# A change to a kernel

A Trainium2 kernel in raw Bass. Each change is traced through the code before it is run; then its result is given, and at the end why.

## The inputs

From the reference program:

~~~python
kernel_name = 'mk_cond_seq_d2_seqx_r4_692fa3'
~~~

The reference program's inputs, by name, type and shape:

~~~text
x: float32 [16, 256, 256]
cond_1024: float32 [16, 256]
mask_BxS_bk1: bool [16, 256]
L0_cond_g1: float32 [256]
L0_cond_g2: float32 [256]
L0_cond_w_qkv: float32 [256, 768]
L0_cond_b_qkv: float32 [768]
L0_cond_w_ao: float32 [256, 256]
L0_cond_b_ao: float32 [256]
L0_cond_w_fc: float32 [256, 2048]
L0_cond_b_fc: float32 [2048]
L0_cond_w_fo: float32 [1024, 256]
L0_cond_b_fo: float32 [256]
L0_cond_w_t1: float32 [256, 512]
L0_cond_b_t1: float32 [512]
L0_cond_w_t2: float32 [256, 1024]
L0_cond_b_t2: float32 [1024]
L1_cond_qkv_w: float32 [768, 256]
L1_cond_qkv_b: float32 [768]
L1_cond_proj_w: float32 [256, 256]
L1_cond_proj_b: float32 [256]
L1_cond_fc1_w: float32 [1024, 256]
L1_cond_fc1_b: float32 [1024]
L1_cond_fc2_w: float32 [256, 1024]
L1_cond_fc2_b: float32 [256]
L1_cond_ada_w: float32 [1536, 256]
L1_cond_ada_b: float32 [1536]
~~~

## The kernel

This version passes the check below. Parts that the changes do not touch are left out, as marked.

~~~python
from contextlib import ExitStack
import numpy as np
import concourse.bass as bass
from concourse import mybir
F32 = mybir.dt.float32
F16 = mybir.dt.float16
U8 = mybir.dt.uint8
ALU = mybir.AluOpType
ACT = mybir.ActivationFunctionType
AX = mybir.AxisListType
P = 128
SEQS, TOK, D, HEADS = 16, 256, 256, 16
HD = D // HEADS
TT = TOK // P
KT = D // P
HID = 4 * D
HT = HID // P
PAIRS = HEADS // 2
ROWS = 64
PARTS = ROWS // HD
MAX_SLOT, MASK_SLOT = 3 * HD, 3 * HD + 2
MAX_UNIT = 64.0
MASK_UNIT = 63232.0
EPS = (float(np.finfo(np.float32).eps), 1e-6)
# ... lines 25 to 43 stand in the diff
        steps += [("hid", HT - 1)]
    else:
        n = HT // 2
        for m in range(n + 2):
# ... lines 48 to 87 stand in the diff
    with ctx:
        def sb(name, shape, dt=F32):
            return ctx.enter_context(nc.sbuf_tensor(name, shape, dt))
# ... lines 91 to 93 left out
        def sem(name):
            if name not in sems:
                sems[name] = ctx.enter_context(nc.semaphore(name))
            return sems[name]
        weights = {}
        chunks = []
        for name, kts, n in (("qkv0", KT, 3 * D), ("ao0", KT, D), ("fc0", KT, 2 * HID), ("fo0", HT, D),
                             ("qkv1", KT, 3 * D), ("ao1", KT, D), ("fc1", KT, HID), ("fo1", HT, D)):
            hi, lo = sb(f"w_{name}_hi", [P, kts, n], F16), sb(f"w_{name}_lo", [P, kts, n], F16)
            weights[name] = (hi, lo)
            src = a[name].rearrange("(k p) n -> p k n", p=P)
            step = max(1, 2048 // n)
# ... lines 106 to 112 stand in the diff
            return 0.5 if chunks[n][0] in ("fo0", "fo1") else 1.0
        def staged(n):
            k, c = chunks[n][2].shape[1:]
            return stage[n % STAGES][:, 0:k * c].rearrange("p (k n) -> p k n", k=k)
        id32, id16 = sb("id32", [P, P]), sb("id16", [P, P], F16)
        consts = sb("consts", [P, 4, TT])
        b_row = sb("b_row", [P, 8 * D])
        b_qkv = (b_row[:, 0:3 * D], b_row[:, 5 * D:8 * D])
# ... lines 121 to 128 left out
        probs = sb("probs", [P, PRING, KT, TOK])
# ... lines 130 to 132 left out
        w_t1 = flat_probs[:, KT * 6 * D:KT * 8 * D].rearrange("p (k n) -> p k n", k=KT)
        w_t2 = [r[:].rearrange("p t c -> p (t c)") for r in (rope_c, rope_s)]
        t1 = sb("t1", [P, 4, SEQS])
        t1_tanh, t1_act = sb("t1_tanh", [P, 2, SEQS]), sb("t1_act", [P, 2, SEQS])
# ... lines 137 to 154 stand in the diff
            rs[s] = sb(f"rs_{s}", [P, 7, TT])
            xn[s] = sb(f"xn_{s}", [P, TT, D])
# ... lines 157 to 176 stand in the diff
        pS = [bank("pS0"), bank("pS1")]
        pX = [bank("pX0"), bank("pX1")]
# ... lines 179 to 184 stand in the diff
            return ap.rearrange("p a b -> p (a b)")
        def over_tiles(ap):
            return ap.unsqueeze(1).to_broadcast([P, TT, ap.shape[-1]])
        class Chain:
            def __init__(self, eng, name, before=0):
                self.eng, self.sem, self.n = eng, sem(name), before
            def link(self, ins):
                ins.then_inc(self.sem, 1)
# ... lines 193 to 200 stand in the diff
            with eng.Fori(2, SEQS - 1) as i:
                for step in iteration(i):
                    do(*step)
            for i in range(SEQS - 1, SEQS + 2):
                for step in iteration(i):
                    do(*step)
        def not_first(s):
            return not (type(s) is int and s == 0)
        def not_last(s):
            return not (type(s) is int and s == SEQS - 1)
# ... lines 211 to 214 left out
        def _(sp):
            sp.dma_start(cond[:], a["cond"].rearrange("(k p) s -> p k s", p=P)).then_inc(sem("cond_in"), 16)
            sp.dma_start(b_col[:], a["b_col"]).then_inc(sem("cols_in"), 16)
            sp.dma_start(w_t1, a["t1"].rearrange("(k p) n -> p k n", p=P)).then_inc(sem("t1_in"), 16)
            for k in range(KT):
                sp.dma_start(w_t2[k], a["t2"][k * P:(k + 1) * P, :]).then_inc(sem("t2_in"), 16)
            sp.dma_start(mask8[:], a["mask"]).then_inc(sem("mask_in"), 16)
            sp.dma_start(gate_b[:], a["gate_b"]).then_inc(sem("gate_b_in"), 16)
            sp.dma_start(w_ada, a["ada"].rearrange("(k p) n -> p k n", p=P)).then_inc(sem("ada_in"), 16)
            sp.dma_start(x0[:], a["x"][0].rearrange("(t p) d -> p t d", p=P)).then_inc(sem("x_in"), 16)
            for n in range(STAGES):
                sp.dma_start(staged(n), chunks[n][1]).then_inc(sem(f"stage{n}_in"), 16)
            sp.dma_start(b_row[:], a["b_row"]).then_inc(sem("rows_in"), 16)
            sp.dma_start(rope[:], a["rope"].rearrange("(t p) c -> p t c", p=P)).then_inc(sem("rope_in"), 16)
            def load_mod(stream, layer, s):
# ... lines 230 to 242 stand in the diff
            sp.dma_start(gates_dram, gates[:]).then_inc(sem("gates_out"), 16)
            sp.wait_ge(sem("mods_out"), 16)
            sp.wait_ge(sem("gates_out"), 16)
# ... lines 246 to 265 stand in the diff
        def _(pool):
            start = Chain(pool, "pool_start")
            start.link(pool.memset(id32[:], 0.0))
            start.link(pool.affine_select(out=id32[:], in_=id32[:], compare_op=ALU.not_equal, fill=1.0, base=0,
# ... lines 270 to 272 left out
            pool.tensor_copy(id16[:], id32[:]).then_inc(sem("ids_made"), 1)
            def rstd(s, layer, seq, job):
# ... lines 275 to 284 left out
                c.link(pool.tensor_tensor(r[:, 4], r[:, 3], r[:, 3], ALU.mult))
                c.link(pool.tensor_tensor(r[:, 5], r[:, 4], r[:, 2], ALU.mult))
                c.link(pool.tensor_tensor(r[:, 4], r[:, 5], consts[:, 0], ALU.mult))
# ... lines 288 to 302 stand in the diff
                    pool.wait_ge(sem("rope_in"), 16)
                for t in range(TT):
                    pool.wait_ge(sem("a_qk"), TT * job + t + 1)
                    x = qk32[:, t].rearrange("p (h c) -> p h c", c=HD)
                    cos = rope[:, t, 0:HD].unsqueeze(1).to_broadcast([P, 2 * HEADS, HD])
                    pool.tensor_tensor(rope_c[:, t].rearrange("p (h c) -> p h c", c=HD), x, cos,
                                       ALU.mult).then_inc(sem("a0_rope"), 1)
                    xp = qk32[:, t].rearrange("p (h i two) -> p h i two", i=HD // 2, two=2)
                    sp_ = rope_s[:, t].rearrange("p (h i two) -> p h i two", i=HD // 2, two=2)
                    for e in range(2):
                        sin = rope[:, t, HD + 8 * e:HD + 8 * e + 8].unsqueeze(1).to_broadcast(
                            [P, 2 * HEADS, HD // 2])
                        pool.tensor_tensor(sp_[:, :, :, e], xp[:, :, :, 1 - e], sin,
                                           ALU.mult).then_inc(sem("a0_rope"), 1)
# ... lines 317 to 326 left out
        def _(act):
# ... lines 328 to 331 left out
            def split_weights(n):
                act.wait_ge(sem(f"stage{n % STAGES}_in"), 16 * (n // STAGES + 1))
                act.activation(chunks[n][2], staged(n), ACT.Copy, scale=halving(n)).then_inc(sem("w_hi"), 1)
            for n in range(last_chunk["ao0"]):
                split_weights(n)
            def modulate(s, layer, seq, job):
                act.wait_ge(sem(f"{s}_turned"), job + 1)
                act.wait_ge(sem(f"mod_{s}{layer}_in"), 16 * (seq + 1))
                m = mod[s, layer]
# ... lines 341 to 368 stand in the diff
                    if h >= PRING:
# ... lines 370 to 383 stand in the diff
                    act.wait_ge(sem("f0_fc"), HT * s + m + 1)
                    if m >= 2:
                        act.wait_ge(sem("f0_hid_lo"), HT * s + m - 1)
                    act.activation(act_work[:, m % 2, 0], pF[m % 2][:, TOK:2 * TOK], ACT.Tanh, scale=0.5,
                                   bias=half_bg[:, m:m + 1]).then_inc(sem("f0_gate"), 1)
                    act.activation(act_work[:, m % 2, 1], pF[m % 2][:, TOK:2 * TOK], ACT.Identity,
                                   bias=b_col[:, HT + m:HT + m + 1]).then_inc(sem("f0_gate"), 1)
                elif stream == "f" and kind == "fc":
# ... lines 392 to 395 left out
                    for j in range(2):
                        act.activation(xs1[:, m % 2, j], pF[m % 2][:, j * TOK:(j + 1) * TOK], ACT.Identity,
                                       bias=b_col[:, 16 + 2 * m + j:17 + 2 * m + j]).then_inc(sem("f1_xs"), 1)
# ... lines 399 to 405 left out
            walk(act, do)
        @block.vector
# ... lines 408 to 417 stand in the diff
            dve.tensor_tensor(cond_silu[:], cond_silu[:], cond[:], ALU.mult).then_inc(sem("cond_silu"), 1)
            dve.wait_ge(sem("cols_in"), 16)
            dve.tensor_scalar(half_bg[:], b_col[:, HT:2 * HT], 0.5, None, ALU.mult).then_inc(sem("half_bg"), 1)
            dve.wait_ge(sem("t1_mm"), 1)
            for m in range(4):
                dve.tensor_scalar(t1[:, m], pS[0][:, m * SEQS:(m + 1) * SEQS], b_col[:, 24 + m:25 + m], None,
                                  ALU.add).then_inc(sem("t1_made"), 1)
# ... lines 425 to 428 left out
            dve.tensor_tensor(t1_act[:], t1_act[:], t1[:, 0:2], ALU.mult).then_inc(sem("t1_act"), 1)
# ... lines 430 to 434 left out
            for m in range(12):
                dve.tensor_scalar(ada[:, m], pX[0][:, m * SEQS:(m + 1) * SEQS], b_col[:, 36 + m:37 + m], None,
                                  ALU.add).then_inc(sem("ada_made"), 1)
# ... lines 438 to 440 left out
            for k in range(KT):
                for st in range(2):
# ... lines 443 to 445 left out
                    c.link(dve.tensor_copy(mods[:, :, 4 * st + 2 + k], tp[:, 4 * st + k]))
                    c.link(dve.tensor_scalar(mods[:, :, 8 + 4 * st + k], ada[:, 6 * st + 2 + k], 1.0, None,
                                             ALU.add))
                    c.link(dve.tensor_copy(mods[:, :, 10 + 4 * st + k], ada[:, 6 * st + k]))
            dve.tensor_copy(mods[:, :, 16:18], mask8[:]).then_inc(sem("mods_made"), 1)
            dve.wait_ge(sem("gates_mm"), 1)
            dve.wait_ge(sem("gate_b_in"), 16)
            for st in range(2):
                c.link(dve.tensor_copy(gates[:, 2 * D * st:2 * D * st + D], pX[1][0:SEQS, D * st:D * st + D]))
                ins = dve.tensor_tensor(gates[:, 2 * D * st + D:2 * D * (st + 1)],
                                        gates[:, 2 * D * st:2 * D * st + D],
                                        gate_b[:, D * st:D * st + D], ALU.mult)
                if st == 0:
                    c.link(ins)
                else:
                    ins.then_inc(sem("gates_made"), 1)
            def split_weights(n):
                dve.wait_ge(sem("w_hi"), n + 1)
                dve.scalar_tensor_tensor(out=chunks[n][3], in0=staged(n), scalar=halving(n), in1=chunks[n][2],
                                         op0=ALU.mult, op1=ALU.subtract).then_inc(sem("w_split"), 1)
# ... lines 466 to 468 left out
            def stats(s, layer, seq, job):
                x = source[s, layer]
                if (s, layer) == ("a", 0):
                    dve.wait_ge(sem("x_in"), 16 * (seq + 1))
# ... lines 473 to 479 stand in the diff
                dve.memset(settled[:], 0.0)
                for t in range(TT):
                    dve.bn_aggr(mv[s][:, t], bn6[s][:, t]).then_inc(sem(f"{s}_moments"), 1)
            def norm(s, layer, seq, job):
                dve.wait_ge(sem(f"{s}_moments"), TT * (job + 1))
                dve.wait_ge(sem(f"{s}_rstd"), job + 1)
                for t in range(TT):
                    r = rs[s][:, 6, t:t + 1]
                    if layer == 0:
                        ins = dve.tensor_scalar(xn[s][:, t], source[s, layer][:, t], r, None, ALU.mult)
                    else:
                        ins = dve.tensor_scalar(xn[s][:, t], source[s, layer][:, t], mv[s][:, t, 0:1], r,
                                                ALU.subtract, ALU.mult)
                    ins.then_inc(sem(f"{s}_xn"), 1)
            def split(s, job):
                dve.wait_ge(sem(f"{s}_h32"), KT * (job + 1))
                dve.tensor_copy(hhi[s][:], h32[s][:]).then_inc(sem(f"{s}_hhi"), 1)
# ... lines 497 to 524 stand in the diff
                elif kind == "norm":
                    norm(stream, layer, s, job)
                elif kind == "split":
# ... lines 528 to 534 stand in the diff
                else:
# ... lines 536 to 549 stand in the diff
                    for t in range(TT):
                        if layer == 0:
                            dve.wait_ge(sem("a0_rope"), 3 * TT * s + 3 * (t + 1))
                            ins = dve.tensor_tensor(qkr[:, t], rope_c[:, t], rope_s[:, t], ALU.add)
                        else:
                            dve.wait_ge(sem("a_qk"), TT * job + t + 1)
                            dve.wait_ge(sem("valid_in"), 16 * (s + 1))
                            ins = dve.tensor_scalar(qkr[:, t], qk32[:, t], valid[:, t:t + 1], None, ALU.mult)
                        ins.then_inc(sem("a_qkr"), 1)
                elif kind == "slots":
                    dve.wait_ge(sem("a_v"), TT * (job + 1))
                    qs, ks = q_rows[:, :, :, MASK_SLOT], k_rows[:, :, :, MASK_SLOT]
                    dve.memset(q_rows[:, :, :, MAX_SLOT:MAX_SLOT + 2], 0.0).then_inc(sem("a_slots"), 1)
                    if layer == 0:
                        dve.memset(qs, 0.0).then_inc(sem("a_slots"), 1)
                        dve.memset(ks, 0.0).then_inc(sem("a_slots"), 1)
                    else:
                        v = valid[:].unsqueeze(2).to_broadcast([P, TT, HEADS])
                        dve.tensor_scalar(qs, v, MASK_UNIT, None, ALU.mult).then_inc(sem("a_slots"), 1)
                        dve.tensor_scalar(ks, v, MASK_UNIT, -MASK_UNIT, ALU.mult, ALU.add).then_inc(
# ... lines 570 to 584 left out
                elif kind == "score":
                    _, t, p = step
# ... lines 587 to 590 left out
                elif kind == "max":
# ... lines 592 to 596 left out
                    dve.tensor_scalar(hi, m, 1 / MAX_UNIT, None, ALU.mult).then_inc(sem("a_max_hi"), 1)
                    dve.wait_ge(sem("a_max_hi"), TT * job + t + 1)
# ... lines 599 to 617 stand in the diff
                if kind != "hid":
                    return
# ... lines 620 to 623 left out
                dve.scalar_tensor_tensor(out=work[:, 0], in0=work[:, 0], scalar=1.0, in1=work[:, 1], op0=ALU.add,
                                         op1=ALU.mult).then_inc(sem("f0_silu"), 1)
                dve.wait_ge(sem("f0_silu"), n)
                dve.scalar_tensor_tensor(out=work[:, 0], in0=pF[m % 2][:, 0:TOK], scalar=b_col[:, m:m + 1],
                                         in1=work[:, 0], op0=ALU.add, op1=ALU.mult).then_inc(sem("f0_hid"), 1)
# ... lines 629 to 655 left out
        def _(pe):
            def small(dst, w, x, n, arrived, signal):
                pe.wait_ge(sem(arrived), 16 * (KT if arrived == "t2_in" else 1))
                for m in range(n):
                    for k in range(KT):
                        ins = pe.matmul(dst[:, m * SEQS:(m + 1) * SEQS], w[k][:, m * P:(m + 1) * P], x[:, k],
# ... lines 662 to 671 left out
            for st in range(2):
                for k in range(KT):
                    ins = pe.transpose(pX[1][0:SEQS, D * st + P * k:D * st + P * (k + 1)],
                                       ada[:, 6 * st + 4 + k], id32[:])
            ins.then_inc(sem("gates_mm"), 1)
# ... lines 677 to 683 stand in the diff
                        ins = pe.transpose(turned[s][:, k * TOK + t * P:k * TOK + (t + 1) * P],
                                           xn[s][:, t, k * P:(k + 1) * P], id32[:])
                ins.then_inc(sem(f"{s}_turned"), 1)
            def three(dst, terms):
                todo = [(l, r) for lh, ll, rh, rl in terms for l, r in ((lh, rh), (lh, rl), (ll, rh))]
                for n, (l, r) in enumerate(todo):
                    ins = pe.matmul(dst, l, r, start=(n == 0), stop=(n == len(todo) - 1))
                return ins
            def weights_ready(name, s):
                if static_start(s):
                    pe.wait_ge(sem("w_split"), last_chunk[name])
            def by_tokens(dst, hi, lo, w, t, cols, kts=KT):
                wh, wl = weights[w]
                tok = slice(t * P, (t + 1) * P)
                return three(dst, [(hi[:, k, tok], lo[:, k, tok], wh[:, k, cols], wl[:, k, cols])
                                   for k in range(kts)])
            def by_features(dst, s, w, m):
                wh, wl = weights[w]
# ... lines 702 to 708 stand in the diff
                ins.then_inc(sem("a_rows_turned"), 1)
            def do(stream, step, layer, s, job):
                kind = step if type(step) in (str, int) else step[0]
                if stream == "w":
                    return
                if kind == "norm":
                    turn_normed(stream, job)
                elif kind == "qkv":
                    weights_ready(f"qkv{layer}", s)
# ... lines 718 to 741 stand in the diff
                    pe.wait_ge(sem("a_max_slots"), TT * job + t + 1)
                    turn_rows(q_rows, t, 4 + t)
                elif kind == "exp":
                    h = step[1]
# ... lines 746 to 756 stand in the diff
                    g = step[1]
                    pe.wait_ge(sem("a_exp"), HEADS * job + 4 * g + 4)
                    if g == 2:
                        pe.wait_ge(sem("a_oT"), 2 * job + 1)
                    for k in range(KT):
# ... lines 762 to 790 stand in the diff
                    if m == 0:
                        weights_ready(f"fc{layer}", s)
                        pe.wait_ge(sem("f_h"), job + 1)
                    if layer == 0:
# ... lines 795 to 797 left out
                        by_features(pF[m % 2][:, TOK:2 * TOK], "f", "fc0", HT + m).then_inc(sem("f0_fc"), 1)
                    else:
# ... lines 800 to 802 left out
                        by_features(pF[m % 2][:, TOK:2 * TOK], "f", "fc1", 2 * m + 1).then_inc(sem("f1_fc"), 1)
# ... lines 804 to 809 left out
                              HT).then_inc(sem("f_fo"), 1)
# ... lines 811 to 816 left out
def kernel(**inputs):
# ... lines 818 to 820 left out
    def rows(n, *names):
        row = np.concatenate([v[k] for k in names])
        return np.broadcast_to(row, (n, row.size))
    def cols(*names):
# ... lines 825 to 850 left out
~~~

## The check

Each version is built for the chip and then run in the instruction-level simulator with its race detector on. The run must end, and the outputs must be finite and agree with the reference within bounds. A version can fail by a data race, a semaphore race, a deadlock, NaN or inf, wrong values, a read of memory that it has not written, or a refusal by the build. The simulator fills memory that was never written with NaN and refuses most reads of bytes that still belong to an earlier tile.

## Change 1, to the kernel above

~~~diff
--- before.py
+++ after.py
@@ -25,19 +25,25 @@
 SCALE = HD ** -0.5
 GELU_C, GELU_A = float(np.sqrt(2.0 / np.pi)), 0.044715
 PRING = 8
-def attention_steps():
-    steps = ["stats", "norm", "split", "qkv", "rot", "slots", "turn"]
-    for t in range(TT):
-        steps += [("score", t, p) for p in range(PAIRS)] + [("max", t)]
+def spread(steps, begin, end):
+    return [(begin + (end - begin) * n / max(1, len(steps) - 1), s) for n, s in enumerate(steps)]
+def front_steps():
+    steps = [(0.0, "stats"), (0.07, "norm"), (0.12, "split"), (0.16, "qkv"), (0.22, "rot"), (0.27, "slots"),
+             (0.32, "turn")]
+    steps += spread([("score", 0, p) for p in range(PAIRS)] + [("max", 0)], 0.38, 0.67)
+    return steps + spread([("score", 1, p) for p in range(PAIRS)] + [("max", 1)], 0.68, 0.97)
+def back_steps():
+    steps = []
     for h in range(HEADS):
         steps.append(("exp", h))
         if h % 4 == 1 and h > 4:
             steps.append(("values", h // 4 - 1))
         if h == 10:
-            steps.append(("heads", 0))
-    return steps + [("values", 3), ("heads", 1), "on", "on_turn", "proj", "res"]
+            steps.append(("evict", 0))
+    steps = spread(steps + [("values", 3), ("evict", 1)], 0.0, 0.7)
+    return steps + [(0.74, "heads"), (0.78, "on"), (0.83, "on_turn"), (0.9, "proj"), (0.96, "res")]
 def ffn_steps(layer):
-    steps = ["stats", "norm", "split"]
+    steps = []
     if layer == 0:
         for m in range(HT):
             steps += [("fc", m)] + ([("hid", m - 1)] if m else [])
@@ -48,40 +54,29 @@
             steps += [("fc", m)] if m < n else []
             steps += [("arg", m - 1)] if 1 <= m <= n else []
             steps += [("hid", m - 2)] if m >= 2 else []
-    return steps + [("fo", 0), ("fo", 1), "res"]
-def merged(attention, ffn):
-    if not attention or not ffn:
-        return [("a", s) for s in attention] + [("f", s) for s in ffn]
-    out, k = [], 0
-    for n, s in enumerate(attention):
-        out.append(("a", s))
-        while k < len(ffn) and (k + 1) * len(attention) <= (n + 1) * len(ffn):
-            out.append(("f", ffn[k]))
-            k += 1
-    return out + [("f", s) for s in ffn[k:]]
+    steps = [(0.01, "stats"), (0.08, "norm"), (0.13, "split")] + spread(steps, 0.18, 0.84)
+    return steps + [(0.87, ("fo", 0)), (0.93, ("fo", 1)), (0.98, "res")]
 def job0(s):
     return 0 if type(s) is int and s == 0 else s * 2 - 1
 def job1(s):
     return 2 * SEQS - 1 if type(s) is int and s == SEQS - 1 else s * 2 + 2
-def iteration(i, first_weights=()):
+def iteration(u, first_weights=()):
     out = []
-    full = type(i) is not int
-    a0 = full or i < SEQS
-    f1 = full or 2 <= i
-    a1 = full or 1 <= i <= SEQS
-    f0 = full or i < SEQS
-    for slot, (has_a, la, sa, ja, has_f, lf, sf, jf) in enumerate((
-        (a0, 0, i, job0, f1, 1, i - 2, job1),
-        (a1, 1, i - 1, job1, f0, 0, i, job0),
+    for slot, jobs in enumerate((
+        (("b", 1, u - 2), ("a", 0, u), ("f", 0, u - 1)),
+        (("b", 0, u), ("a", 1, u - 1), ("f", 1, u - 2)),
     )):
-        steps = merged(attention_steps() if has_a else [], ffn_steps(lf) if has_f else [])
-        todo = list(first_weights[slot]) if first_weights else []
-        for n, (stream, step) in enumerate(steps):
-            if todo and n % 3 == 1:
-                out.append(("w", todo.pop(0), 0, 0, 0))
-            layer, s, j = (la, sa, ja) if stream == "a" else (lf, sf, jf)
-            out.append((stream, step, layer, s, j(s)))
-        out += [("w", k, 0, 0, 0) for k in todo]
+        placed = []
+        for stream, layer, s in jobs:
+            if type(u) is int and not 0 <= s < SEQS:
+                continue
+            steps = {"a": front_steps, "b": back_steps}[stream]() if stream != "f" else ffn_steps(layer)
+            job = (job1 if layer else job0)(s)
+            placed += [(at, (stream, step, layer, s, job)) for at, step in steps]
+        if first_weights:
+            placed += spread([("w", k, 0, 0, 0) for k in first_weights[slot]], 0.05, 0.9)
+        placed.sort(key=lambda x: x[0])
+        out += [x for _, x in placed]
     return out
 def build(nc, a, out):
     ctx = ExitStack()
@@ -106,7 +101,7 @@
             for k in range(0, kts, step):
                 e = min(k + step, kts)
                 chunks.append((name, src[:, k:e, :], hi[:, k:e, :], lo[:, k:e, :]))
-        STAGES = 3
+        STAGES = 2
         stage = [sb(f"stage{n}", [P, 2048]) for n in range(STAGES)]
         last_chunk = {name: n + 1 for n, (name, *_) in enumerate(chunks)}
         def halving(n):
@@ -137,18 +132,18 @@
         tp = sb("tp", [P, 8, SEQS])
         ada = sb("ada", [P, 12, SEQS])
         mask8, mods = sb("mask8", [P, SEQS, TT], U8), sb("mods", [P, SEQS, 18])
-        gate_b = sb("gate_b", [SEQS, 2 * D])
+        gate_b = sb("gate_bias", [SEQS, 2 * D])
         gates = sb("gates", [SEQS, 4 * D])
         mods_dram = nc.dram_tensor("mods_dram", (SEQS, P, 18), F32, kind="Internal").ap()
         gates_dram = nc.dram_tensor("gates_dram", (SEQS, 4 * D), F32, kind="Internal").ap()
         mod = {("a", 0): sb("mod_a0", [P, 4]), ("a", 1): sb("mod_a1", [P, 4]),
                ("f", 0): sb("mod_f0", [P, 4]), ("f", 1): sb("mod_f1", [P, 4])}
         valid = sb("valid", [P, TT])
-        gate = {"a": sb("gate_a", [P, 2, D]), "f": sb("gate_f", [P, 2, D])}
+        gate = {"b": sb("gate_b", [P, 2, D]), "f": sb("gate_f", [P, 2, D])}
         x0, x1, x2, x3, y = (sb(n, [P, TT, D]) for n in ("x0", "x1", "x2", "x3", "y"))
         source = {("a", 0): x0, ("f", 0): x1, ("a", 1): x2, ("f", 1): x3}
-        target = {("a", 0): x1, ("f", 0): x2, ("a", 1): x3, ("f", 1): y}
-        bn6, mv, rs, xn, h32, hhi, hlo, xb, gated = {}, {}, {}, {}, {}, {}, {}, {}, {}
+        target = {("b", 0): x1, ("f", 0): x2, ("b", 1): x3, ("f", 1): y}
+        bn6, mv, rs, xn, h32, hhi, hlo, xb = {}, {}, {}, {}, {}, {}, {}, {}
         for s in "af":
             bn6[s] = sb(f"bn6_{s}", [P, TT, 6])
             mv[s] = sb(f"mv_{s}", [P, TT, 2])
@@ -157,20 +152,25 @@
             h32[s] = sb(f"h32_{s}", [P, KT, TOK])
             hhi[s] = sb(f"hhi_{s}", [P, KT, TOK], F16)
             hlo[s] = sb(f"hlo_{s}", [P, KT, TOK], F16)
-            xb[s] = sb(f"xb_{s}", [P, TT, D])
-            gated[s] = xn[s]
+        for key in ("b", 0), ("b", 1), ("f", 0):
+            xb[key] = sb(f"xb_{key[0]}{key[1]}", [P, TT, D])
+        xb["f", 1] = xb["f", 0]
         settled = sb("settled", [P, 1])
         qk32 = sb("qk32", [P, TT, 2 * D])
         qkr = rope_c
         q_rows = sb("q_rows", [P, TT, HEADS, ROWS], F16)
         k_rows = sb("k_rows", [P, TT, HEADS, ROWS], F16)
-        qT = sb("qT", [P, PAIRS, TOK], F16)
-        kT = sb("kT", [P, PAIRS, 2, TOK], F16)
-        v_ones = sb("v_ones", [P, TT, HEADS, 2 * HD])
+        qT = [sb("qT", [P, PAIRS, TOK], F16)[:],
+              stage[1][:, 0:1024].bitcast(F16).rearrange("p (r t) -> p r t", r=PAIRS)]
+        kT = [sb("kT", [P, PAIRS, 2, TOK], F16)[:],
+              stage[0][:, :].bitcast(F16).rearrange("p (r e t) -> p r e t", r=PAIRS, e=2)]
+        v_ones = [sb("v_ones", [P, TT, HEADS, 2 * HD])[:],
+                  stage[1][:, 1024:2048].rearrange("p (t h c) -> p t h c", t=TT, h=HEADS)]
         neg_max = sb("neg_max", [P, TT, HEADS])
         oT = sb("oT", [P, 2, 2, TOK])
         den = sb("den", [P, TT, HEADS, 1])
         on = sb("on", [P, TT, D])
+        gated = {"b": on, "f": xn["f"]}
         ohi, olo = sb("ohi", [P, KT, TOK], F16), sb("olo", [P, KT, TOK], F16)
         xs1, act_work = sb("xs1", [P, 2, 2, TOK]), sb("act_work", [P, 2, 2, TOK])
         hid_hi, hid_lo = sb("hid_hi", [P, HT, TOK], F16), sb("hid_lo", [P, HT, TOK], F16)
@@ -179,6 +179,7 @@
         pV, pT = bank("pV"), bank("pT")
         pF = [bank("pF0"), bank("pF1")]
         turned = {"a": pT, "f": pF[0]}
+        rows_bank = [pS[0], pS[1], pT, pS[1], pT, pT]
         def tiles(ap, n=2):
             return ap.rearrange("p (t c) -> p t c", t=n)
         def flat(ap):
@@ -193,8 +194,8 @@
                 self.n = self.n + 1
                 self.eng.wait_ge(self.sem, self.n)
         def walk(eng, do, loop=True):
-            lw = [list(range(last_chunk["ao0"], last_chunk["fo0"])),
-                  list(range(last_chunk["fo0"], len(chunks)))]
+            lw = [list(range(last_chunk["ao0"], last_chunk["fc0"])),
+                  list(range(last_chunk["fc0"], len(chunks))) + ["end"]]
             for i in range(2):
                 for step in iteration(i, lw if i == 0 else ()):
                     do(*step)
@@ -230,13 +231,13 @@
                 col = 8 * layer + (4 if stream == "f" else 0)
                 sp.dma_start(mod[stream, layer][:], mods_dram[s, :, col:col + 4]).then_inc(
                     sem(f"mod_{stream}{layer}_in"), 16)
-                if layer:
-                    c = 0 if stream == "a" else 2 * D
-                    sp.dma_start(gate[stream][:].rearrange("p g d -> p (g d)"),
-                                 gates_dram[s, c:c + 2 * D].partition_broadcast(P)).then_inc(
-                                     sem(f"gate_{stream}_in"), 16)
-                    if stream == "a":
-                        sp.dma_start(valid[:], mods_dram[s, :, 16:18]).then_inc(sem("valid_in"), 16)
+                if (stream, layer) == ("a", 1):
+                    sp.dma_start(valid[:], mods_dram[s, :, 16:18]).then_inc(sem("valid_in"), 16)
+            def load_gate(stream, s):
+                c = 0 if stream == "b" else 2 * D
+                sp.dma_start(gate[stream][:].rearrange("p g d -> p (g d)"),
+                             gates_dram[s, c:c + 2 * D].partition_broadcast(P)).then_inc(
+                                 sem(f"gate_{stream}_in"), 16)
             sp.wait_ge(sem("mods_made"), 1)
             sp.dma_start(mods_dram.rearrange("s p c -> p s c"), mods[:]).then_inc(sem("mods_out"), 16)
             sp.wait_ge(sem("gates_made"), 1)
@@ -246,20 +247,29 @@
             for stream in "af":
                 for layer in range(2):
                     load_mod(stream, layer, 0)
+            load_gate("b", 0)
+            load_gate("f", 0)
             for n in range(STAGES, len(chunks)):
                 sp.wait_ge(sem("w_split"), n - STAGES + 1)
                 sp.dma_start(staged(n), chunks[n][1]).then_inc(sem(f"stage{n % STAGES}_in"), 16)
             def do(stream, step, layer, s, job):
-                if step != "res":
-                    return
-                sp.wait_ge(sem(f"{stream}_done"), job + 1)
-                if (stream, layer) == ("f", 1):
-                    sp.dma_start(out[s].rearrange("(t p) d -> p t d", p=P), y[:]).then_inc(sem("y_out"), 16)
-                if not_last(s):
-                    if (stream, layer) == ("a", 0):
-                        sp.dma_start(x0[:], a["x"][s + 1].rearrange("(t p) d -> p t d", p=P)).then_inc(
-                            sem("x_in"), 16)
-                    load_mod(stream, layer, s + 1)
+                if (stream, step) == ("a", ("max", 1)):
+                    if not_last(s):
+                        sp.wait_ge(sem("a_qT"), 4 * (job + 1))
+                        if layer == 0:
+                            sp.wait_ge(sem("a0_xb"), s + 1)
+                            sp.dma_start(x0[:], a["x"][s + 1].rearrange("(t p) d -> p t d", p=P)).then_inc(
+                                sem("x_in"), 16)
+                        load_mod("a", layer, s + 1)
+                elif step == "res":
+                    sp.wait_ge(sem(f"{stream}_done"), job + 1)
+                    if (stream, layer) == ("f", 1):
+                        sp.dma_start(out[s].rearrange("(t p) d -> p t d", p=P), y[:]).then_inc(sem("y_out"), 16)
+                    if not_last(s):
+                        if stream == "f":
+                            load_mod("f", layer, s + 1)
+                        if layer:
+                            load_gate(stream, s + 1)
             walk(sp, do)
             sp.wait_ge(sem("y_out"), 16 * SEQS)
         @block.gpsimd
@@ -288,15 +298,19 @@
                 c.link(pool.tensor_tensor(r[:, 5], r[:, 4], consts[:, 3], ALU.add))
                 pool.tensor_tensor(r[:, 6], r[:, 3], r[:, 5], ALU.mult).then_inc(sem(f"{s}_rstd"), 1)
             def with_bias(s, layer, seq, job):
-                pool.wait_ge(sem(f"{s}_done"), job)
+                to = "b" if s == "a" else "f"
+                if s == "f":
+                    pool.wait_ge(sem("f_done"), job)
+                elif not_first(seq):
+                    pool.wait_ge(sem("b_done"), (job1 if layer else job0)(seq - 1) + 1)
                 if layer == 0:
                     if static_start(seq):
                         pool.wait_ge(sem("rows_in"), 16)
                     bias = b_ao0 if s == "a" else b_fo0
                 else:
-                    pool.wait_ge(sem(f"gate_{s}_in"), 16 * (seq + 1))
-                    bias = gate[s][:, 1]
-                pool.tensor_tensor(xb[s][:], source[s, layer][:], over_tiles(bias), ALU.add).then_inc(
+                    pool.wait_ge(sem(f"gate_{to}_in"), 16 * (seq + 1))
+                    bias = gate[to][:, 1]
+                pool.tensor_tensor(xb[to, layer][:], source[s, layer][:], over_tiles(bias), ALU.add).then_inc(
                     sem(f"{s}{layer}_xb"), 1)
             def rotate(seq, job):
                 if static_start(seq):
@@ -341,28 +355,33 @@
                 for k in range(KT):
                     act.activation(h32[s][:, k], turned[s][:, k * TOK:(k + 1) * TOK], ACT.Identity,
                                    bias=m[:, 2 + k:3 + k], scale=m[:, k:k + 1]).then_inc(sem(f"{s}_h32"), 1)
-            def keep_turned(job, n):
+            def keep_turned(layer, job, n):
                 act.wait_ge(sem("a_rows_turned"), 6 * job + n + 1)
                 t = n % 2
-                src = (pT, pV)[t][:, :].bitcast(F16).rearrange("p (r c) -> p r c", r=PAIRS)
+                src = rows_bank[n][:, :].bitcast(F16).rearrange("p (r c) -> p r c", r=PAIRS)
                 cols = slice(t * P, (t + 1) * P)
                 if n < 2:
                     for e in range(2):
                         rows = slice(e * ROWS, (e + 1) * ROWS)
-                        act.activation(kT[rows, :, e, cols], src[rows], ACT.Copy).then_inc(sem("a_kT"), 1)
+                        act.activation(kT[layer][rows, :, e, cols], src[rows], ACT.Copy).then_inc(sem("a_kT"), 1)
                 else:
-                    act.activation(qT[:, :, cols], src, ACT.Copy).then_inc(sem("a_qT"), 1)
+                    act.activation(qT[layer][:, :, cols], src, ACT.Copy).then_inc(sem("a_qT"), 1)
             def do(stream, step, layer, s, job):
                 kind = step if type(step) is str or type(step) is int else step[0]
                 if stream == "w":
-                    split_weights(step)
+                    if step != "end":
+                        split_weights(step)
                 elif kind == "norm":
                     modulate(stream, layer, s, job)
                 elif kind == "turn":
+                    if not_first(s):
+                        act.wait_ge(sem("b_done"), (job1 if layer else job0)(s - 1) + 1)
+                    elif layer:
+                        act.wait_ge(sem("stages_over"), 2)
                     for n in range(4):
-                        keep_turned(job, n)
+                        keep_turned(layer, job, n)
                 elif kind == "max":
-                    keep_turned(job, 4 + step[1])
+                    keep_turned(layer, job, 4 + step[1])
                 elif kind == "exp":
                     h = step[1]
                     act.wait_ge(sem("a_scoresT"), HEADS * job + h + 1)
@@ -370,14 +389,14 @@
                         act.wait_ge(sem("a_values"), 4 * job + h // 4 - 1)
                     act.activation(probs[:, h % PRING].rearrange("p k t -> p (k t)"), pX[h % 2][:, :], ACT.Exp,
                                    scale=SCALE).then_inc(sem("a_exp"), 1)
-                elif kind == "heads":
+                elif kind == "evict":
                     g = step[1]
                     act.wait_ge(sem("a_values"), 4 * job + 2 * g + 2)
                     act.activation(oT[:, g].rearrange("p q t -> p (q t)"), pV[:, :], ACT.Copy).then_inc(
                         sem("a_oT"), 1)
                 elif kind == "on_turn":
                     act.wait_ge(sem("a_on_turned"), job + 1)
-                    act.activation(ohi[:].rearrange("p k t -> p (k t)"), pT[:, :], ACT.Copy).then_inc(
+                    act.activation(ohi[:].rearrange("p k t -> p (k t)"), pV[:, :], ACT.Copy).then_inc(
                         sem("a_ohi"), 1)
                 elif stream == "f" and kind == "fc" and layer == 0:
                     m = step[1]
@@ -408,10 +427,10 @@
         def _(dve):
             dve.memset(q_rows[:], 0.0).then_inc(sem("rows_made"), 1)
             dve.memset(k_rows[:], 0.0).then_inc(sem("rows_made"), 1)
-            dve.memset(kT[:], 0.0).then_inc(sem("rows_made"), 1)
+            dve.memset(kT[0], 0.0).then_inc(sem("rows_made"), 1)
             dve.wait_ge(sem("rows_made"), 3)
             dve.memset(k_rows[:, :, :, MAX_SLOT:MAX_SLOT + 2], MAX_UNIT).then_inc(sem("rows_made"), 1)
-            dve.memset(v_ones[:], 1.0).then_inc(sem("ones_made"), 1)
+            dve.memset(v_ones[0], 1.0).then_inc(sem("ones_made"), 1)
             c = Chain(dve, "mod_part")
             dve.wait_ge(sem("cond_tanh"), 1)
             c.link(dve.tensor_scalar(cond_silu[:], cond_tanh[:], 0.5, 0.5, ALU.mult, ALU.add))
@@ -473,7 +492,7 @@
                 elif s == "a":
                     dve.wait_ge(sem("f_done"), job0(seq) + 1)
                 else:
-                    dve.wait_ge(sem("a_done"), (job1 if layer else job0)(seq) + 1)
+                    dve.wait_ge(sem("b_done"), (job1 if layer else job0)(seq) + 1)
                 for t in range(TT):
                     dve.bn_stats(bn6[s][:, t], x[:, t]).then_inc(sem(f"{s}_bn"), 1)
                 dve.wait_ge(sem(f"{s}_bn"), TT * (job + 1))
@@ -497,28 +516,28 @@
                 dve.wait_ge(sem(f"{s}_hhi"), job + 1)
                 dve.tensor_tensor(hlo[s][:], h32[s][:], hhi[s][:], ALU.subtract).then_inc(sem(f"{s}_h"), 1)
             def residual(s, layer, seq, job):
-                bank_ = pV if s == "a" else pF[0]
-                if s == "a":
-                    dve.wait_ge(sem("a_proj"), job + 1)
-                else:
-                    dve.wait_ge(sem("f_fo"), TT * (job + 1))
-                dve.wait_ge(sem(f"{s}{layer}_xb"), seq + 1)
+                dve.wait_ge(sem("a_proj"), job + 1) if s == "b" else dve.wait_ge(sem("f_fo"), TT * (job + 1))
+                dve.wait_ge(sem(f"{'a' if s == 'b' else 'f'}{layer}_xb"), seq + 1)
                 if (s, layer) == ("f", 1):
                     if not_first(seq):
                         dve.wait_ge(sem("y_out"), 16 * seq)
                 elif not_first(seq):
-                    dve.wait_ge(sem({("a", 0): "f0_xb", ("f", 0): "a1_xb", ("a", 1): "f1_xb"}[s, layer]), seq)
-                total = tiles(bank_[:, :])
+                    dve.wait_ge(sem({("b", 0): "f0_xb", ("f", 0): "a1_xb", ("b", 1): "f1_xb"}[s, layer]), seq)
+                total = tiles((pX[0] if s == "b" else pF[0])[:, :])
                 if layer:
                     dve.tensor_tensor(gated[s][:], total, over_tiles(gate[s][:, 0]), ALU.mult).then_inc(
                         sem(f"{s}1_gated"), 1)
                     dve.wait_ge(sem(f"{s}1_gated"), seq + 1)
                     total = gated[s][:]
-                dve.tensor_tensor(target[s, layer][:], total, xb[s][:], ALU.add).then_inc(
+                dve.tensor_tensor(target[s, layer][:], total, xb[s, layer][:], ALU.add).then_inc(
                     sem(f"{s}_done"), 1)
             def do(stream, step, layer, s, job):
                 kind = step if type(step) in (str, int) else step[0]
-                if stream == "w":
+                if step == "end":
+                    dve.wait_ge(sem("w_split"), len(chunks))
+                    dve.memset(kT[1], 0.0).then_inc(sem("stages_over"), 1)
+                    dve.memset(v_ones[1], 1.0).then_inc(sem("stages_over"), 1)
+                elif stream == "w":
                     split_weights(step)
                 elif kind == "stats":
                     stats(stream, layer, s, job)
@@ -528,7 +547,7 @@
                     split(stream, job)
                 elif kind == "res":
                     residual(stream, layer, s, job)
-                elif stream == "a":
+                elif stream in "ab":
                     attention(kind, step, layer, s, job)
                 elif layer == 0:
                     ffn0(kind, step, s)
@@ -536,14 +555,18 @@
                     ffn1(kind, step, s)
             def attention(kind, step, layer, s, job):
                 if kind == "qkv":
-                    if type(s) is int and s == 0:
+                    if not_first(s):
+                        dve.wait_ge(sem("b_done"), (job1 if layer else job0)(s - 1) + 1)
+                    else:
                         dve.wait_ge(sem("ones_made"), 1)
+                        if layer:
+                            dve.wait_ge(sem("stages_over"), 2)
                     for t in range(TT):
                         dve.wait_ge(sem("a_qkv"), TT * job + t + 1)
                         dve.tensor_tensor(qk32[:, t], pS[t][:, :], b_qkv[layer][:, 0:2 * D], ALU.add).then_inc(
                             sem("a_qk"), 1)
-                        dve.tensor_tensor(v_ones[:, t, :, 0:HD],
-                                          pX[t][:, 0:D].rearrange("p (h c) -> p h c", c=HD),
+                        dve.tensor_tensor(v_ones[layer][:, t, :, 0:HD],
+                                          pT[:, t * D:(t + 1) * D].rearrange("p (h c) -> p h c", c=HD),
                                           b_qkv[layer][:, 2 * D:3 * D].rearrange("p (h c) -> p h c", c=HD),
                                           ALU.add).then_inc(sem("a_v"), 1)
                 elif kind == "rot":
@@ -599,19 +622,19 @@
                     dve.scalar_tensor_tensor(out=lo, in0=m, scalar=1 / MAX_UNIT, in1=hi, op0=ALU.mult,
                                              op1=ALU.subtract).then_inc(sem("a_max_slots"), 1)
                 elif kind == "on":
-                    dve.wait_ge(sem("a_heads"), 2 * job + 2)
+                    dve.wait_ge(sem("a_heads"), job + 1)
                     for t in range(TT):
-                        o = pS[t][:, :].rearrange("p (h c) -> p h c", c=2 * HD)
+                        o = pX[t][:, :].rearrange("p (h c) -> p h c", c=2 * HD)
                         dve.reciprocal(den[:, t], o[:, :, HD:HD + 1]).then_inc(sem("a_den"), 1)
                     for t in range(TT):
-                        o = pS[t][:, :].rearrange("p (h c) -> p h c", c=2 * HD)
+                        o = pX[t][:, :].rearrange("p (h c) -> p h c", c=2 * HD)
                         dve.wait_ge(sem("a_den"), TT * job + t + 1)
                         dve.tensor_tensor(on[:, t].rearrange("p (h c) -> p h c", c=HD), o[:, :, 0:HD],
                                           den[:, t].to_broadcast([P, HEADS, HD]), ALU.mult).then_inc(
                                               sem("a_on"), 1)
                 elif kind == "on_turn":
                     dve.wait_ge(sem("a_ohi"), job + 1)
-                    dve.tensor_tensor(olo[:].rearrange("p k t -> p (k t)"), pT[:, :],
+                    dve.tensor_tensor(olo[:].rearrange("p k t -> p (k t)"), pV[:, :],
                                       ohi[:].rearrange("p k t -> p (k t)"), ALU.subtract).then_inc(
                                           sem("a_o"), 1)
             def ffn0(kind, step, s):
@@ -677,7 +700,7 @@
             pe.wait_ge(sem("gates_made"), 1)
             pe.wait_ge(sem("rows_made"), 4)
             def turn_normed(s, job):
-                pe.wait_ge(sem(f"{s}_done"), job)
+                pe.wait_ge(sem("a_qT"), 4 * job) if s == "a" else pe.wait_ge(sem("f_done"), job)
                 for t in range(TT):
                     pe.wait_ge(sem(f"{s}_xn"), TT * job + t + 1)
                     for k in range(KT):
@@ -702,7 +725,7 @@
                 c = slice(m * P, (m + 1) * P)
                 return three(dst, [(wh[:, k, c], wl[:, k, c], hhi[s][:, k], hlo[s][:, k]) for k in range(KT)])
             def turn_rows(rows, t, n):
-                dst = (pT, pV)[t][:, :].bitcast(F16)
+                dst = rows_bank[n][:, :].bitcast(F16)
                 for p in range(PAIRS):
                     ins = pe.transpose(dst[:, p * P:(p + 1) * P],
                                        rows[:, t, 2 * p:2 * p + 2].rearrange("p h c -> p (h c)"), id16[:])
@@ -718,24 +741,26 @@
                     pe.wait_ge(sem("a_h"), job + 1)
                     for t in range(TT):
                         by_tokens(pS[t][:, :], hhi["a"], hlo["a"], f"qkv{layer}", t, slice(0, 2 * D))
-                        by_tokens(pX[t][:, 0:D], hhi["a"], hlo["a"], f"qkv{layer}", t,
+                        by_tokens(pT[:, t * D:(t + 1) * D], hhi["a"], hlo["a"], f"qkv{layer}", t,
                                   slice(2 * D, 3 * D)).then_inc(sem("a_qkv"), 1)
                 elif kind == "turn":
                     pe.wait_ge(sem("a_slots"), 3 * (job + 1))
                     for t in range(TT):
                         pe.wait_ge(sem("a_rows"), 4 * job + 2 * (t + 1))
                         turn_rows(k_rows, t, t)
-                    for t in range(TT):
-                        pe.wait_ge(sem("a_kT"), 4 * job + 2 * (t + 1))
-                        turn_rows(q_rows, t, 2 + t)
+                    pe.wait_ge(sem("a_v"), TT * (job + 1))
+                    turn_rows(q_rows, 0, 2)
+                    pe.wait_ge(sem("a_kT"), 4 * (job + 1))
+                    turn_rows(q_rows, 1, 3)
                 elif kind == "score":
                     _, t, p = step
                     n = t * PAIRS + p
-                    pe.wait_ge(sem("a_qT"), 4 * job + t + 1)
+                    if n == 0:
+                        pe.wait_ge(sem("a_qT"), 4 * job + 2)
                     if n >= 2:
                         pe.wait_ge(sem("a_max"), 16 * job + n - 1)
-                    pe.matmul(pS[p % 2][:, :], qT[:, p, t * P:(t + 1) * P],
-                              kT[:, p].rearrange("p e t -> p (e t)"), start=True, stop=True).then_inc(
+                    pe.matmul(pS[p % 2][:, :], qT[layer][:, p, t * P:(t + 1) * P],
+                              kT[layer][:, p].rearrange("p e t -> p (e t)"), start=True, stop=True).then_inc(
                                   sem("a_scores"), 1)
                 elif kind == "max":
                     t = step[1]
@@ -746,11 +771,12 @@
                     if h == 0:
                         pe.wait_ge(sem("a_qT"), 4 * job + 4)
                         pe.wait_ge(sem("a_v"), TT * (job + 1))
+                        pe.wait_ge(sem("b_done"), job)
                     if h >= 2:
                         pe.wait_ge(sem("a_exp"), HEADS * job + h - 1)
                     for k in range(KT):
                         ins = pe.matmul(pX[h % 2][:, k * TOK:(k + 1) * TOK],
-                                        kT[:, h // 2, h % 2, k * P:(k + 1) * P], qT[:, h // 2],
+                                        kT[layer][:, h // 2, h % 2, k * P:(k + 1) * P], qT[layer][:, h // 2],
                                         start=True, stop=True)
                     ins.then_inc(sem("a_scoresT"), 1)
                 elif kind == "values":
@@ -762,29 +788,30 @@
                         for j in range(4):
                             h = 4 * g + j
                             ins = pe.matmul(pV[32 * j:32 * j + 32, (g % 2) * TOK:(g % 2 + 1) * TOK],
-                                            v_ones[:, k, h], probs[:, h % PRING, k],
+                                            v_ones[layer][:, k, h], probs[:, h % PRING, k],
                                             start=(k == 0), stop=(k == KT - 1))
                     ins.then_inc(sem("a_values"), 1)
                 elif kind == "heads":
-                    g = step[1]
-                    pe.wait_ge(sem("a_oT"), 2 * job + g + 1)
-                    for q in range(2):
-                        for t in range(TT):
-                            c = (2 * g + q) * P
-                            ins = pe.transpose(pS[t][:, c:c + P], oT[:, g, q, t * P:(t + 1) * P], id32[:])
+                    pe.wait_ge(sem("a_exp"), HEADS * (job + 1))
+                    for g in range(2):
+                        pe.wait_ge(sem("a_oT"), 2 * job + g + 1)
+                        for q in range(2):
+                            for t in range(TT):
+                                c = (2 * g + q) * P
+                                ins = pe.transpose(pX[t][:, c:c + P], oT[:, g, q, t * P:(t + 1) * P], id32[:])
                     ins.then_inc(sem("a_heads"), 1)
                 elif kind == "on_turn":
                     for t in range(TT):
                         pe.wait_ge(sem("a_on"), TT * job + t + 1)
                         for k in range(KT):
-                            ins = pe.transpose(pT[:, k * TOK + t * P:k * TOK + (t + 1) * P],
+                            ins = pe.transpose(pV[:, k * TOK + t * P:k * TOK + (t + 1) * P],
                                                on[:, t, k * P:(k + 1) * P], id32[:])
                     ins.then_inc(sem("a_on_turned"), 1)
                 elif kind == "proj":
                     weights_ready(f"ao{layer}", s)
                     pe.wait_ge(sem("a_o"), job + 1)
                     for t in range(TT):
-                        ins = by_tokens(pV[:, t * D:(t + 1) * D], ohi, olo, f"ao{layer}", t, slice(0, D))
+                        ins = by_tokens(pX[0][:, t * D:(t + 1) * D], ohi, olo, f"ao{layer}", t, slice(0, D))
                     ins.then_inc(sem("a_proj"), 1)
                 elif kind == "fc":
                     m = step[1]
~~~

### Trace

1. The hunks in order.
- Step lists: attention splits into `front_steps` (stream "a") and `back_steps` (stream "b"). `iteration` places a, b and f by position. `("heads", g)` becomes `("evict", g)` plus one "heads".
- `STAGES` goes from 3 to 2.
- The SBUF tensor for the gate bias is renamed "gate_bias". `gate` gets key "b" with tensor name "gate_b". `target` and `gated` get "b". `xb` has three buffers.
- `qT`, `kT` and `v_ones` become lists per layer. The layer 1 ones lie in `stage[0]` and `stage[1]`.
- `rows_bank` spreads six turned blocks over pS0, pS1 and pT.
- `walk` moves the weight boundaries and adds "end".
- SP: `load_gate` is new, with semaphore `gate_{stream}_in`. The x0 and "a" mod reloads move to ("max", 1).
- Pool: `with_bias` waits on `b_done` and `gate_{to}_in`.
- ACT: "turn" waits on `b_done` or `stages_over`, and evictions go to the new banks.
- DVE: memsets of `kT[1]` and `v_ones[1]`; waits on `b_done`; V from pT, heads from pX, on_turn from pV, residual from pX[0].
- PE: matching bank moves and waits.

2. Job numbering. `iteration(0)` gives a0(0)=0, then b0(0)=0. For u=1: a0(1)=1, f0(0)=0, b0(1)=1, a1(0)=2. For u=2: b1(0)=2, a0(2)=3, f0(1)=1, then b0(2)=3, a1(1)=4, f1(0)=2. For u=16: b1(14)=30, f0(15)=29, a1(15)=31, f1(14)=30. For u=17: b1(15)=31 and f1(15)=31. Each stream counts 0..31 with no gap, so `a_done`-style counts stay aligned.

3. Does the alias of the stages with layer 1 buffers hold? "end" sorts after the last split, since `spread` puts it last at 0.9 in slot 1 of u=0. DVE executes `dve.wait_ge(sem("w_split"), len(chunks))`; each `w_split` follows its `w_hi`, so both readers of the stages are finished. `stages_over` reaches 2, and ACT ("turn") and DVE ("qkv") wait for 2 at a1(0), where s is the plain integer 0 in u=1. That closes the alias.

4. Can two stages deadlock? SP waits `w_split >= n - 1` before chunk n. ACT's split of chunk n needs DVE's split of n-2, which stands earlier in the common order. SP reaches its walk only late in u=0, but a0(0) and b0(0) need only loads issued before. No cycle.

5. Weights of layer 1 at symbolic s. `weights_ready("ao1", s)` for b1(0) runs in the loop, and the body of `static_start` is left out. PE at a1(0) waits for `a_kT`, ACT gave it after `stages_over`, and DVE gave that after all of `w_split`. The order follows without the helper.

6. The pT bank for blocks 4 and 5. `rows_bank[4]` and `rows_bank[5]` are both pT, and PE's "max" waits only for `a_max_slots`. Is ACT's eviction of block 4 ordered before PE writes block 5? Between ("max", 0) at 0.67 and ("max", 1) at 0.97, DVE in most slots runs "hid" steps needing ACT's results for later "fc" or "arg" steps, or weight splits waiting on `w_hi` in u=0. ACT is strict FIFO by the Trainium skill's PSUM page, so those signals come after the eviction. The hidden waits of "hid" carry some of this; no failure is printed here.

7. pT for the next job: `turn_normed("a")` waits `a_qT >= 4*job`, all six blocks less the two k blocks, four increments per job. Block 2 waits `a_v`, since V sits in pT; block 3 in pS1 waits `a_kT >= 4*(job+1)`. Scores in pS wait `a_qT >= 4*job + 2`. Closed.

8. pX and pV belong to stream b. "exp" h=0 waits `b_done >= job`, covering the residual's read of pX[0]. "heads" waits `a_exp >= 16*(job+1)` before overwriting pX, and both `a_oT` values come before on_turn writes pV. "proj" overwrites pX[0] after `a_o`, which follows `a_on`. Closed.

9. New name check for the gate load. `load_gate("b", s)` increments `sem(f"gate_{stream}_in")`, that is "gate_b_in". The helper `sem(name)` returns the existing object for a known name. The initial code already has `sp.dma_start(gate_b[:], a["gate_b"]).then_inc(sem("gate_b_in"), 16)`. The tensor name collision was removed by "gate_bias", yet the semaphore name was not changed. Are the counts shifted?

10. Values of `gate_b_in`: the bias load gives 16, `load_gate("b", 0)` gives 32, and `load_gate("b", 1)`, after b1(0), gives 48. Pool runs `pool.wait_ge(sem(f"gate_{to}_in"), 16 * (seq + 1))` with `to = "b"` for layer 1. For seq 0 it waits 16, met by the bias load alone. For seq 1 it waits 32, met by the load of sequence 0. For seq 15 it waits 256, one load short of 272.

11. Does another wait order the load before Pool's read of `gate["b"][:, 1]`? In u=2 slot 0, b1(0) ends with `b_done` 3. SP then issues `load_gate("b", 1)`. Pool, for a1(1) at the start of slot 1, waits `b_done >= job1(0)+1 = 3`: the very value that releases SP. Neither waits for the other, so the DMA can write `gate["b"]` while Pool reads it. The Trainium skill's DMA page says only the full completion increment shows that data has landed, with a fixed cost of about 2 µs. DVE's `over_tiles(gate["b"][:, 0])` in `residual` waits `a1_xb`, which inherits the same short wait.

12. At seq 0, u=1, Pool's wait for 16 does not count `load_gate("b", 0)` either. The timing there is loose, so the bytes are probably right. DVE's early `wait_ge(sem("gate_b_in"), 16)` is safe: `load_gate("b", 0)` is issued only after `gates_made` and `gates_out`, so only the bias load can meet it. The fault would likely show as unordered memory accesses rather than an ambiguous wait.

13. Weighing. The missing order in steps 10 and 11 stands on every schedule, from a1(1) on. Wrong values (the bias row of the preceding sequence) could follow, but the race detector meets the unordered DMA write and Pool read of `gate["b"]` first. The forecast is a data race on that buffer, caused by the shared "gate_b_in".

Verdict before the run: it fails with a data race (chance of passing: 4 in 100).

### Result

The version failed with a data race.

~~~text
PsumBankConflict: PSUM bank conflict (core 0): DVE READ(pT) and the earlier PE WRITE(pT) both use PSUM bank 5, partitions 0-31, and nothing orders them: the earlier instruction is PE instruction #80 and engine DVE is only synchronized with PE instructions through #68.
Prior Instruction I-3391 :  PE Matmult out=[dt.float32@pT_set+256:[[512, 128], [1, 256]]] in=[dt.float16@w_qkv0_hi_set+1280:[[1536, 128], [1, 256]], dt.float16@hlo_a_set+384:[[512, 128], [1, 128]]] start_tensor_calc=False stop_tensor_calc=True tile_size=(128, 128) tile_position=(0, 0)  update:S[a_qkv]++1
Current Instruction I-1788 : DVE TensorTensor out=[dt.float32@v_ones_set:[[1024, 128], [32, 16], [1, 16]]] in=[dt.float32@pT_set:[[512, 128], [1, 256]], dt.float32@b_row_set+512:[[2048, 128], [1, 256]]] op=AluOpType.add  update:S[a_v]++1
~~~

## Trying a fix

DVE I-1788 reads columns 0 to 255 of pT, the V half of t=0. PE #80, I-3391, writes columns 256 to 511, the V half of t=1, in the same bank 5. DVE waited only for `a_qkv` at `TT * job + 1`, which covers PE through #68; the six QK and six V matmuls of t=1 end at #80. Replacing `pX[t][:, 0:D]` by `pT[:, t * D:(t + 1) * D]` set it off. DVE must wait for both V groups before reading pT; the QK reads keep separate banks. Two printed slips are mended too: `gate_b_in` counts the bias load and the gate loads together, as steps 9 to 11 found, and block 5 overwrites block 4 in pT with no direct wait for its eviction, as step 6 asked.

~~~diff
--- before.py
+++ after.py
@@ -221,5 +221,5 @@
                 sp.dma_start(w_t2[k], a["t2"][k * P:(k + 1) * P, :]).then_inc(sem("t2_in"), 16)
             sp.dma_start(mask8[:], a["mask"]).then_inc(sem("mask_in"), 16)
-            sp.dma_start(gate_b[:], a["gate_b"]).then_inc(sem("gate_b_in"), 16)
+            sp.dma_start(gate_b[:], a["gate_b"]).then_inc(sem("gate_bias_in"), 16)
             sp.dma_start(w_ada, a["ada"].rearrange("(k p) n -> p k n", p=P)).then_inc(sem("ada_in"), 16)
             sp.dma_start(x0[:], a["x"][0].rearrange("(t p) d -> p t d", p=P)).then_inc(sem("x_in"), 16)
@@ -469,5 +469,5 @@
             dve.tensor_copy(mods[:, :, 16:18], mask8[:]).then_inc(sem("mods_made"), 1)
             dve.wait_ge(sem("gates_mm"), 1)
-            dve.wait_ge(sem("gate_b_in"), 16)
+            dve.wait_ge(sem("gate_bias_in"), 16)
             for st in range(2):
                 c.link(dve.tensor_copy(gates[:, 2 * D * st:2 * D * st + D], pX[1][0:SEQS, D * st:D * st + D]))
@@ -566,4 +566,5 @@
                         dve.tensor_tensor(qk32[:, t], pS[t][:, :], b_qkv[layer][:, 0:2 * D], ALU.add).then_inc(
                             sem("a_qk"), 1)
+                        dve.wait_ge(sem("a_qkv"), TT * (job + 1))
                         dve.tensor_tensor(v_ones[layer][:, t, :, 0:HD],
                                           pT[:, t * D:(t + 1) * D].rearrange("p (h c) -> p h c", c=HD),
@@ -766,4 +767,6 @@
                     t = step[1]
                     pe.wait_ge(sem("a_max_slots"), TT * job + t + 1)
+                    if t:
+                        pe.wait_ge(sem("a_qT"), 4 * job + 3)
                     turn_rows(q_rows, t, 4 + t)
                 elif kind == "exp":
~~~

PE issues both `a_qkv` increments without needing `a_v`, so the stronger DVE wait cannot deadlock, and PE's next write to pT waits for both `a_v` counts. The bias gets its own semaphore, so gate loads match `16 * (seq + 1)`. Eviction of block 4 is the third `a_qT` increment of a job and precedes block 5 in every list. One more semaphore is used. Left-out lines of Pool remain the risk. Chance of passing: 80 in 100.

The patched version passed the check.

The run confirms that the patched version passes the simulator's check; it was not run on a chip. The new `a_qkv` wait cures the fault and gives up the overlap of tile 0's V add with tile 1's matmuls. `gate_bias_in` restores the gate counts. No run tested it or the added `a_qT` wait alone, so neither is proven needed. Parts of the kernel are left out, so the printed code alone does not rule out further gaps.

## Why change 1 failed

The deciding rule is the Trainium skill's PSUM page: two engines must not use one bank × quadrant at once, even at disjoint columns. Before the change the V tiles went to `pX[t]`, one bank per tile, and that kept the per-tile handshake safe.

By the same page a chip can be harmed too: an overlap raises `PSUM_COLLISION` and colliding reads mostly get wrong data (not run).

The trace in hindsight. A race was forecast, but by another cause. Step 7 looked at pT, noted "V sits in pT" and wrote "Closed" after testing later writers; it did not test tile 0's read against tile 1's write. Step 13's "the race detector meets the unordered DMA write and Pool read of `gate["b"]` first" is false: the pT conflict in job 0 comes first. Steps 9 to 12 describe a second fault, likely real, but no run showed it. Its counts hold: 16 from the bias load plus 16 × 16 is 272, against a last wait of 256. The patched version removes this fault with `gate_bias_in`. Step 6 rested on left-out lines and a guess; the patched version adds the direct `a_qT` wait for block 4, so its pass does not settle whether the other waits were enough.

To carry over. When per-tile PSUM outputs are moved from separate banks into halves of one bank, check whether the wait for the first tile still lets a reader run while PE writes the next. Disjoint columns do not separate them.
